# A change to a kernel

A Trainium2 kernel in raw Bass. Each change is traced through the code before it is run; then its result is given, and at the end why.

## The inputs

From the reference program:

~~~python
kernel_name = 'mk_vit_tower_d2_tok_img768_r4_24424e'
~~~

The reference program's inputs, by name, type and shape:

~~~text
x: float32 [64, 3, 64, 64]
L0_tok_ln_gamma: float32 [3840]
L0_tok_ln_beta: float32 [3840]
L0_tok_w: float32 [3840, 192]
L0_tok_b: float32 [192]
L0_attn_w_qkv: float32 [192, 576]
L0_attn_b_qkv: float32 [576]
L0_attn_scale: float32 [12]
L0_attn_w_proj: float32 [192, 192]
L0_attn_b_proj: float32 [192]
L0_ffn_gumbel_weights: float32 [3]
L0_ffn_n1l_g: float32 [192]
L0_ffn_n1l_b: float32 [192]
L0_ffn_n1s_g: float32 [192]
L0_ffn_n1s_b: float32 [192]
L0_ffn_w_qkv: float32 [192, 576]
L0_ffn_w_proj: float32 [192, 192]
L0_ffn_b_proj: float32 [192]
L0_ffn_n2l_g: float32 [192]
L0_ffn_n2l_b: float32 [192]
L0_ffn_n2s_g: float32 [192]
L0_ffn_n2s_b: float32 [192]
L0_ffn_w_fc1: float32 [192, 768]
L0_ffn_b_fc1: float32 [768]
L0_ffn_w_fc2: float32 [768, 192]
L0_ffn_b_fc2: float32 [192]
L1_attn_W_attn: float32 [576, 192]
L1_attn_W_out: float32 [192, 192]
L1_attn_lambda_q1: float32 [8]
L1_attn_lambda_k1: float32 [8]
L1_attn_lambda_q2: float32 [8]
L1_attn_lambda_k2: float32 [8]
L1_ffn_Wg: float32 [192, 4]
L1_ffn_bg: float32 [4]
L1_ffn_We: float32 [4, 192, 8]
L1_ffn_be: float32 [4, 8]
L1_ffn_W1: float32 [4, 8, 192, 768]
L1_ffn_b1: float32 [4, 8, 768]
L1_ffn_W2: float32 [4, 8, 768, 192]
L1_ffn_b2: float32 [4, 8, 192]
~~~

## The kernel

This version passes the check below. Parts that the changes do not touch are left out, as marked.

~~~python
from contextlib import ExitStack
import numpy as np
import concourse.bass as bass
from concourse import mybir
from concourse.alu_op_type import AluOpType as ALU
ACT = mybir.ActivationFunctionType
F32 = mybir.dt.float32
U32 = mybir.dt.uint32
I32 = mybir.dt.int32
F16 = mybir.dt.float16
AX_X = mybir.AxisListType.X
P = 128
# ... lines 13 to 18 left out
D = 192
# ... lines 20 to 26 left out
HID = 768
MC = HID // P
# ... lines 29 to 33 left out
BETAS, SQUARES, SQUARES_AT = 4, (5, 7), 256
NPATCH = PATCH * PATCH * NSH * NCH
KEEP = (D, D // 2, D // 3)
G, E, KG, KE = 4, 8, 2, 4
NE = G * E
EPS_LN, EPS_GATE = 1e-5, 1e-6
LAMBDA_INIT = 0.8 - 0.6 * float(np.exp(-0.3 * 12))
KSEL = KG * KE
# ... lines 42 to 50 stand in the diff
WEIGH = 4
FIRST = 16
CELL = E * E + E
PACK, PACKED = 3, (NE + 1) // 3
NEG = -1.0e30
def tower_order():
    return [
        ("tok", "T", 0), ("pixels", "T", (0, 6)), ("ln", "A", 0), ("put", "A", 0), ("xT", "A", 0), ("pixels", "T", (6, 8)), ("qk", "A", (0, 0)),
# ... lines 59 to 85 left out
        ("cT", "R", 1), ("rows", "R", (4, 8)), ("begin", "R", 1), ("table", "R", 0),
    ]
def pixel_layout():
# ... lines 89 to 91 left out
    rows = np.full((NSH, FC * FP), -1, np.int64)
    for f, (c, i, j) in enumerate(order):
        for v, (di, dj) in enumerate(moves):
# ... lines 95 to 98 left out
def attended(n, s):
    return tuple(4 * n + s - d if 0 <= s - d < 4 else None for d in range(3))
# ... lines 101 to 107 left out
def vit_tower(nc, a, out):
    ctx = ExitStack()
    with ctx:
        def sb(name, shape, dtype=F32):
            return ctx.enter_context(nc.sbuf_tensor(name, shape, dtype))
        normed_rows = nc.dram_tensor("normed_rows", (TOK + P, ROWN), F32, kind="Internal").ap()
        sems = {}
        def sem(name):
            if name not in sems:
                sems[name] = ctx.enter_context(nc.semaphore(name))
            return sems[name]
        ident = sb("ident", [P, P])
# ... lines 120 to 135 left out
        b1_sb = sb("b1_sb", [P, MC])
# ... lines 137 to 142 left out
        weights["D"] = sb("wqkvD", [HC, 2, 3 * D])
        wout = {L: sb(f"wout{L}", [HC, 2, D]) for L in "ABS"}
        wout["D"] = sb("woutD", [P, 2, D])
# ... lines 146 to 194 left out
        at = [0]
        def view(parts, n):
            v = arena[0:parts, at[0]:at[0] + n]
            at[0] += n
            return v
# ... lines 200 to 209 left out
        at[0] = 0
# ... lines 211 to 216 left out
        behind_heads = at[0]
        qbd, prob, spread_v, qk = [], [], [], []
        for n in range(2):
            at[0] = n * behind_heads
# ... lines 221 to 224 left out
            if n == 0:
                hT_large = view(P, MC * HALF).rearrange("p (m t) -> p m t", m=MC)
                assert at[0] <= behind_heads
        ptbd = [view(P, H * P).rearrange("p (h b i) -> p h b i", h=H, b=TB) for _ in range(3)]
        behind_attention = at[0]
        at[0] = behind_heads
        hT = [view(P, MC * HALF).rearrange("p (m t) -> p m t", m=MC) for _ in range(3)] + [hT_large]
        at[0] = behind_heads
# ... lines 233 to 237 left out
        earlier = view(P, (T + 1) * NE).rearrange("p (t e) -> p t e", t=T + 1)
# ... lines 239 to 244 left out
        tilecmp = view(P, NE * (T - 1)).rearrange("p (e k) -> p e k", e=NE)
        cT = view(NE, T * P).rearrange("p (t x) -> p t x", t=T)
        y = view(P, T * D).rearrange("p (t d) -> p t d", t=T)
        xrow = view(P, T * ROWN).rearrange("p (t n) -> p t n", t=T)
        padrow = view(P, ROWN)
        assert max(at[0], behind_attention) <= 24320
        at[0] = 0
# ... lines 252 to 259 stand in the diff
        mo_w2 = [w2_space[:], w2small[:, 0:W2N]] + [view(P, W2N) for _ in range(2)]
        assert at[0] <= behind_heads
        gparts = {}
        gat = 0
        for which, r_, n_ in (("G", 4, G), ("E", 4 * G, E)):
            for part, size in (("sel", r_ * n_), ("d", r_ * n_), ("mx", r_)):
                v = gwork[:, gat:gat + size]
                gparts[which, part] = v.rearrange("p (r e) -> p r e", e=n_) if part != "mx" else v
# ... lines 268 to 270 left out
        bank = [ctx.enter_context(nc.psum_tensor(f"bank{i}", [P, 512], F32)) for i in range(8)]
        full = [sem(f"bank{i}_full") for i in range(8)]
        free = [sem(f"bank{i}_free") for i in range(8)]
        uses, used = {}, [0] * 8
        turn, by_turn = {}, []
        def use(b, *key):
            uses[key] = (b, used[b])
            used[b] += 1
        def claim(*key):
            b, k = uses[key]
            if k:
                nc.tensor.wait_ge(free[b], k)
            return bank[b]
        def filled(eng, *key):
            b, k = uses[key]
            eng.wait_ge(full[b], k + 1)
            return bank[b]
        def was_read(eng, *key):
            b, k = uses[key]
            eng.wait_ge(free[b], k + 1)
        def full_of(*key):
            return full[uses[key][0]]
        def free_of(*key):
            return free[uses[key][0]]
        ORDER = tower_order()
        def plan(step, L, n):
            if step == "tok" and n == 0:
                for t in range(T):
                    use(t, "tok", t)
            elif step == "xT":
                for k in range(2):
                    use((k if n == 0 or L != "D" else 2 if n < 4 else 0), L, "xT", n, k)
            elif step == "qk":
                half, f = n
                for o in (f, 2 + f):
                    use(2 + o // 2, L, "qk", half, o)
            elif step == "V":
                for t in range(4 * n, 4 * n + 4):
                    use(t % 2, L, "V", t)
            elif step == "front":
                half, f = n
                use(2 + f, L, "score", half, f)
            elif step == "av":
                t, q, p = attended(*n)
                if t is not None:
                    turn[L, t] = len(by_turn)
                    by_turn.append((L, t))
                    use(4, L, "PT", t)
                if q is not None:
                    use(5 + turn[L, q] % 2, L, "oT", q)
                if p is not None:
                    use(7, L, "proj", p)
            elif step == "bias":
                use(7, "bias")
            elif step == "fc1":
                half, part, i = n
                for m in range(3 * part, 3 * part + 3):
                    use(m % 3, "fc1", i, m)
            elif step == "fc2":
                use(n % 3 if n < 4 else n % 2, "fc2", n)
            elif step == "heads_in":
                use(4 + n % 2, L, "qk", n)
                use(6, L, "V", n)
            elif step == "heads_out":
                use(7, L, "oT", n)
            elif step == "heads_proj":
                use(3, L, "proj", n)
            elif step == "norm":
                for q in range(*GROUPS[n]):
                    use(q % 2, "R", "xT", q)
                use(2, "logit", n)
            elif step == "places":
                use(4, "place", n)
            elif step == "counts":
# ... lines 345 to 351 stand in the diff
                for q in range(*GROUPS[n], 2):
                    use(1 + q // 2 % 2, "y0", q)
        for entry in ORDER:
            plan(*entry)
        use(3, "landed")
        moe_base = list(used)
        lots = {}
        def load(eng, lot, dst, src):
# ... lines 360 to 366 left out
        def load_expert(eng, u, e):
            one = bass.ds(e, 1)
            eng.dma_start(mo_w1[u], a["moe_w1"][one].rearrange("o p n -> p (o n)")).then_inc(sem(f"in_expert{u}"), 16)
            eng.dma_start(mo_w2[u], a["moe_w2"][one].rearrange("o p n -> p (o n)")).then_inc(sem(f"in_expert{u}"), 16)
        def expert_start(eng, e, least):
            return eng.value_load(starts[0:1, bass.ds(e, 1)], min_val=least, max_val=MAXT)
        block = ctx.enter_context(nc.Block())
        @block.sync
        def _(sp):
# ... lines 376 to 382 left out
            load(sp, "const", ident[:], a["ident"])
# ... lines 384 to 413 left out
            for g, (t0, t1) in enumerate(GROUPS):
# ... lines 415 to 423 left out
        def _(pool):
# ... lines 425 to 441 left out
            def gumbel():
# ... lines 443 to 456 left out
                for i in range(3):
                    nc.gpsimd.tensor_scalar(out=w2s[i][:], in0=w2[:, :, 0:KEEP[i]], scalar1=gum[:, i:i + 1], scalar2=None, op0=ALU.mult).then_inc(sem("small_weights"), 1)
# ... lines 459 to 469 left out
            def add_bias(L, n):
# ... lines 471 to 476 left out
                for t in range(4 * n, 4 * n + 4):
                    pool.wait_ge(sem(f"normed_{L}"), t + 1)
                    nc.gpsimd.tensor_tensor(out=res[:, t, :], in0=res[:, t, :], in1=by[:], op=ALU.add).then_inc(sem(f"biased_{L}"), 1)
            def weigh(t):
# ... lines 481 to 487 left out
                for b in range(0, H, H // WEIGH):
                    s = slice(b, b + H // WEIGH)
                    nc.gpsimd.tensor_tensor(out=o[:, s], in0=repeat(p[:, s], 3, HD), in1=repeat(v[:, s], 2, H), op=ALU.mult).then_inc(sem("D_weighed"), 1)
# ... lines 491 to 522 left out
            nc.gpsimd.tensor_tensor(out=packed[:, 1, :], in0=packed[:, 1, :], in1=packed[:, 0, :], op=ALU.add).then_inc(sem("starts_packed"), 1)
            pool.wait_ge(sem("padding_begun"), 16)
            for s in range(2):
                if s:
                    pool.wait_ge(sem("accumulated0"), 16)
                pool.indirect_dma_start(out=out, out_offset=bass.IndirectOffsetOnAxis(ap=number_u[:, 0:1], axis=0),
                                        in_=padrow[:, 0:D], in_offset=None, compute_op=ALU.add).then_inc(sem(f"accumulated{s}"), 16)
# ... lines 530 to 533 left out
            for n in range(4):
                if n:
                    pool.wait_ge(sem("rows_in"), 16 * n)
                if n >= STAGE:
                    pool.wait_ge(sem("rows_staged"), n - STAGE + 1)
                pool.indirect_dma_start(out=mo_stage[:, n % STAGE * ROWN:(n % STAGE + 1) * ROWN], out_offset=None, in_=normed_rows,
                                        in_offset=bass.IndirectOffsetOnAxis(ap=table_u[:, n:n + 1], axis=0)).then_inc(sem("rows_in"), 16)
            pool.wait_ge(sem("sums_begun"), 16 * T)
            pool.wait_ge(sem("landing_known"), 1)
            with pool.Fori(0, pairs) as pair:
                for s in range(2):
# ... lines 545 to 547 left out
                    added, result = pool.snap(pair * 16 + 16), pool.snap(i + 1)
                    pool.wait_ge(sem(f"accumulated{s}"), added)
# ... lines 550 to 554 left out
                    pool.indirect_dma_start(out=mo_stage[:, s * ROWN:(s + 1) * ROWN], out_offset=None, in_=normed_rows,
                                            in_offset=bass.IndirectOffsetOnAxis(ap=fetch_u[:, s:s + 1], axis=0)).then_inc(sem("rows_in"), 16)
# ... lines 557 to 560 left out
                    pool.indirect_dma_start(out=out, out_offset=bass.IndirectOffsetOnAxis(ap=number_u[:, s:s + 1], axis=0),
                                            in_=mo_res[:, s * D:(s + 1) * D], in_offset=None, compute_op=ALU.add).then_inc(sem(f"accumulated{s}"), 16)
            for s in range(2):
                pool.wait_ge(sem(f"accumulated{s}"), pool.snap(pairs * 16 + 16))
                pool.sem_inc(sem("adding"), 1)
            pool.wait_ge(sem("rows_in"), pool.snap(pairs * 32 + 64))
            pool.sem_inc(sem("fetching"), 1)
        @block.scalar
        def _(act):
# ... lines 570 to 573 left out
            def store_squares(n):
                act.wait_ge(sem("square_sums"), n + 1)
                nc.scalar.activation(square_rows[:, n * P:(n + 1) * P], bank[SQUARES[n]][:, SQUARES_AT:SQUARES_AT + P], ACT.Copy).then_inc(sem("square_rows"), 1)
# ... lines 577 to 581 left out
            nc.scalar.activation(beta_rows, bank[BETAS][:, 0:D], ACT.Copy, scale=1.0 / SQ).then_inc(sem("beta_rows"), 1)
# ... lines 583 to 705 left out
                    gate_exps(n)
                elif step_name == "rows":
                    number_rows(*n)
                elif step_name == "cT":
                    chosen_columns(*GROUPS[n])
                elif step_name == "begin":
                    sums_begin(*GROUPS[n])
# ... lines 713 to 725 stand in the diff
            first, end = expert_start(act, 0, 0), expert_start(act, 1, 1)
            for e in range(NE):
                after = expert_start(act, e + 2, 1) if e + 2 <= NE else None
                expert(e, first, end)
                first, end = end, after
        @block.vector
        def _(dve):
# ... lines 733 to 737 left out
            tt, ts, stt = nc.vector.tensor_tensor, nc.vector.tensor_scalar, nc.vector.scalar_tensor_tensor
            loaded(dve, "fold")
            nc.vector.tensor_copy(weff[:, :, D:D + 1], cnt.unsqueeze(2)).then_inc(sem("means_column"), 1)
            def beta_part(c):
                if c:
                    dve.wait_ge(sem("beta_step"), c)
                    ins = stt(out=betasum, in0=w5[:, c, ONPE, :], scalar=beta5[:, ONPE, c:c + 1], in1=betasum, op0=ALU.mult, op1=ALU.add)
                else:
                    ins = ts(out=betasum, in0=w5[:, c, ONPE, :], scalar1=beta5[:, ONPE, c:c + 1], scalar2=None, op0=ALU.mult)
                ins.then_inc(sem("beta_step"), 1)
            def fold_part(c):
                dve.wait_ge(sem("weff"), c + 1)
                if c:
                    dve.wait_ge(sem("fold_step"), c)
                    ins = tt(out=foldsum, in0=foldsum, in1=weff[:, c, 0:D], op=ALU.add)
# ... lines 753 to 755 left out
            for c in range(FC):
                dve.wait_ge(sem(f"in_filters{c}"), 16)
                ins = ts(out=weff[:, c, 0:D], in0=w5[:, c, 0, :], scalar1=gamma5[:, 0, c:c + 1], scalar2=None, op0=ALU.mult)
                for v in range(NSH):
                    if v:
                        ins = stt(out=weff[:, c, 0:D], in0=w5[:, c, v, :], scalar=gamma5[:, v, c:c + 1], in1=weff[:, c, 0:D], op0=ALU.mult, op1=ALU.add)
# ... lines 762 to 772 left out
            def tokenize(n):
                if n == 0:
                    filled(dve, "tok", 0)
                    filled(dve, "tok", 1)
                    nc.vector.tensor_copy(cbias[:], bank[0][:, 256:256 + D])
                    link(nc.vector.tensor_copy(colsum[:], bank[1][:, 256:256 + D]))
# ... lines 779 to 783 left out
                link(tt(out=tokst[:, s, 2:3], in0=tokst[:, s, 0:1], in1=tokst[:, s, 0:1], op=ALU.mult))
                link(tt(out=tokst[:, s, 2:3], in0=tokst[:, s, 1:2], in1=tokst[:, s, 2:3], op=ALU.subtract))
                ts(out=tokst[:, s, 2:3], in0=tokst[:, s, 2:3], scalar1=EPS_LN, scalar2=None, op0=ALU.add).then_inc(sem("tokvar"), 1)
                dve.wait_ge(sem("tokrstd"), n + 1)
                link(ts(out=tokst[:, s, 3:4], in0=tokst[:, s, 3:4], scalar1=-1.0, scalar2=None, op0=ALU.mult))
                for t in range(4 * n, 4 * n + 5):
                    if t < 4 * n + 4:
                        ps = bank[uses["tok", t][0]]
                        stt(out=tmpt[:, t % 2, :], in0=colsum[:], scalar=tokst[:, t, 0:1], in1=ps[:, 0:D], op0=ALU.mult, op1=ALU.subtract).then_inc(free_of("tok", t), 1)
                    if t > 4 * n:
                        q = t - 1
                        was_read(dve, "tok", q)
                        link(stt(out=h[:, q, :], in0=tmpt[:, q % 2, :], scalar=tokst[:, q, 3:4], in1=cbias[:], op0=ALU.mult, op1=ALU.add))
# ... lines 797 to 817 left out
            def layernorm(L, n):
                src, dst = STREAMS[L]
                dve.wait_ge(sem("ln_rstd"), ln[L, n])
                for t in range(*group(L, n)):
                    ts(out=dst[:, t, :], in0=src[:, t, :], scalar1=mv[:, t, 0:1], scalar2=rstd[:, t:t + 1],
                       op0=ALU.subtract, op1=ALU.mult).then_inc(sem(f"normed_{L}"), 1)
# ... lines 824 to 829 left out
            def softmax_front(L, n, f):
# ... lines 831 to 833 left out
                if L == "A":
                    stt(out=p, in0=sc, scalar=cols_sb[:, COL["scaleA"] + f:COL["scaleA"] + f + 1], in1=repeat(selfmask[:], 1, IB), op0=ALU.mult, op1=ALU.add).then_inc(free_of(L, "score", n, f), 1)
# ... lines 836 to 839 left out
            def softmax_back(L, n, f):
# ... lines 841 to 844 left out
                tt(out=p, in0=p, in1=repeat(srec[:, f, :], 2, NTOK), op=ALU.mult).then_inc(sem(f"{L}_probs"), 1)
            def attend(L, n, s):
                res = {"A": h, "B": z}[L]
                t, _, p = attended(n, s)
                if t is not None:
# ... lines 850 to 854 left out
                    tt(out=ptbd[k % 3], in0=repeat(src, 2, TB),
                       in1=repeat(repeat(blockmask[:], 1, H), 3, NTOK), op=ALU.mult).then_inc(free_of(L, "PT", t), 1)
                if p is not None:
                    dve.wait_ge(sem(f"biased_{L}"), p + 1)
                    ps = filled(dve, L, "proj", p)
                    tt(out=res[:, p, :], in0=ps[:, 0:D], in1=res[:, p, :], op=ALU.add).then_inc(free_of(L, "proj", p), 1)
            def add_ffn(t):
                dve.wait_ge(sem("biased_M"), t + 1)
                ps = filled(dve, "fc2", t)
                tt(out=z[:, t, :], in0=ps[:, 0:D], in1=z[:, t, :], op=ALU.add).then_inc(free_of("fc2", t), 1)
# ... lines 865 to 881 left out
            def choose_top(which, lg, R, n, k):
# ... lines 883 to 885 left out
                if which == "E":
                    cells = cmpa[:, 0:R * CELL]
                    flat = lg.rearrange("p r e -> p (r e)")
                    for w in (n // 2, n // 4, n // 8):
                        pairs = flat.rearrange("p (q s w) -> p q s w", s=2, w=w)
                        low, high = pairs[:, :, 0, :], pairs[:, :, 1, :]
# ... lines 892 to 914 left out
            def normalize_rows(n):
                dve.wait_ge(sem("ln_rstd"), ln["R", n])
                for t in range(*GROUPS[n]):
                    ts(out=xrow[:, t, 0:D], in0=h[:, t, :], scalar1=mv[:, t, 0:1], scalar2=rstd[:, t:t + 1],
                       op0=ALU.subtract, op1=ALU.mult).then_inc(sem("normed_R"), 1)
            def gates(g, t0, t1):
# ... lines 921 to 928 left out
                tt(out=lgE.rearrange("p (r g) e -> p r (g e)", r=R), in0=lg[:, :, G:G + NE], in1=repeat(route[:, G:G + NE], 1, R), op=ALU.add).then_inc(free_of("logit", g), 1)
# ... lines 930 to 943 left out
            def slots(g, t0, t1):
# ... lines 945 to 948 left out
                tt(out=mine, in0=place, in1=repeat(slot1[:], 1, R), op=ALU.add).then_inc(free_of("place", g), 1)
# ... lines 950 to 985 left out
            def number_tokens(part, c0, c1):
                ps = filled(dve, "table", part)
                link(ts(out=padding[:, c0:c1], in0=ps[:, 0:c1 - c0], scalar1=0.0, scalar2=numbers[:, 0:1], op0=ALU.is_equal, op1=ALU.mult))
                stt(out=table_u[:, c0:c1], in0=ps[:, 0:c1 - c0], scalar=float(TOK), in1=padding[:, c0:c1], op0=ALU.add, op1=ALU.add).then_inc(free_of("table", part), 1)
                was_read(dve, "table", part)
            def count_tiles():
# ... lines 992 to 997 left out
                link(nc.vector.tensor_tensor_scan(out=tiles_f[:, 2, :], data0=ones[:, 0:NE], data1=tiles_f[:, 1, :], initial=0.0, op0=ALU.mult, op1=ALU.add))
                link(nc.vector.tensor_copy(starts[:, 1:NE + 1], tiles_f[:, 2, :]))
                link(ts(out=odd, in0=starts[:, NE:NE + 1], scalar1=1, scalar2=None, op0=ALU.bitwise_and))
                link(stt(out=first_f[:, 0:NE], in0=tiles_f[:, 2, :], scalar=numbers[:, 0:1], in1=tiles_f[:, 1, :], op0=ALU.is_le, op1=ALU.mult))
                nc.vector.reduce_sum(first_f[:, NE:NE + 1], first_f[:, 0:NE], AX_X).then_inc(sem("first_tiles"), 1)
                link(tt(out=starts[:, NE:NE + 1], in0=starts[:, NE:NE + 1], in1=odd, op=ALU.add))
                link(ts(out=starts[:, NE + 1:NE + 2], in0=starts[:, NE:NE + 1], scalar1=1, scalar2=None, op0=ALU.logical_shift_right))
                nc.vector.memset(starts[:, 0:1], 0).then_inc(sem("table_ready"), 1)
            def head_scores(t):
# ... lines 1007 to 1011 left out
                tt(out=pr, in0=repeat(k, 1, H), in1=repeat(q, 2, H), op=ALU.mult).then_inc(free_of("D", "qk", t), 1)
# ... lines 1013 to 1018 left out
            def head_probs(q):
# ... lines 1020 to 1024 left out
                link(tt(out=mx, in0=mx, in1=headfac[:].rearrange("p s h -> p (s h)"), op=ALU.mult))
                link(tt(out=sc3, in0=sc3, in1=repeat(mx, 2, H), op=ALU.mult))
                if q >= 2:
                    dve.wait_ge(sem("D_weighed"), WEIGH * (q - 1))
                tt(out=peff[q % 2], in0=sc[:, 0:H * H], in1=sc[:, H * H:2 * H * H], op=ALU.add).then_inc(sem("D_probs"), 1)
            def add_heads(q):
                ps = filled(dve, "D", "proj", q)
                tt(out=h[:, q, :], in0=ps[:, 0:D], in1=h[:, q, :], op=ALU.add).then_inc(free_of("D", "proj", q), 1)
            for step_name, L, n in ORDER:
# ... lines 1034 to 1042 left out
                elif step_name == "bias":
                    loaded(dve, "small")
                    ps = filled(dve, "bias")
                    tt(out=bias["A"][:], in0=ps[:, 0:D], in1=bias["A"][:], op=ALU.add).then_inc(free_of("bias"), 1)
# ... lines 1047 to 1074 left out
                elif step_name == "table":
                    build_table()
            ps = filled(dve, "landed")
            nc.vector.tensor_copy(landed[:], ps[0:1, 0:P]).then_inc(free_of("landed"), 1)
            was_read(dve, "landed")
            link(nc.vector.tensor_copy(parity[:], iota[0:1, :]))
            link(ts(out=parity[:], in0=parity[:], scalar1=1, scalar2=None, op0=ALU.bitwise_and))
            link(tt(out=landed[:], in0=landed[:], in1=parity[:], op=ALU.add))
            link(ts(out=landed[:], in0=landed[:], scalar1=1, scalar2=None, op0=ALU.logical_shift_right))
            link(ts(out=landed[:], in0=landed[:], scalar1=16, scalar2=16, op0=ALU.mult, op1=ALU.add))
# ... lines 1085 to 1097 stand in the diff
            take_columns(0)
            stage_rows(1)
            with dve.Fori(0, NE) as e:
                first = dve.value_load(starts[0:1, bass.ds(e, 1)], min_val=0, max_val=MAXT - 1)
                end = dve.value_load(starts[0:1, bass.ds(e + 1, 1)], min_val=1, max_val=MAXT)
                with dve.Fori(first, end) as i:
                    take_columns(i + 1)
# ... lines 1105 to 1120 stand in the diff
            mm = nc.tensor.matmul
            pe.wait_ge(sem("ones_set"), 2)
            def tokens(n, c):
                pe.wait_ge(sem("weff"), c + 1)
                pe.wait_ge(sem(f"in_later{c}" if n else f"in_pixels{c}"), 16)
                for t in range(*GROUPS[n]):
                    ps = claim("tok", t) if c == 0 else bank[t]
                    at = (t - 4 * n) * P
                    mm(ps[:, 0:D + 1], xf[n][:, c, at:at + P], weff[:, c, :], start=(c == 0), stop=(c == FC - 1))
            def squares(n, c):
                pe.wait_ge(sem("squares"), squared[n, c])
                for q in range(4):
                    ins = mm(bank[SQUARES[n]][q * SQ:(q + 1) * SQ, SQUARES_AT:SQUARES_AT + P], cnt_wide[:, c, :], xsq[n][:, c, q * P:(q + 1) * P],
# ... lines 1134 to 1137 left out
            def betas(c):
                pe.wait_ge(sem(f"in_filters{c}"), 16)
                for v in range(ONPE):
                    ins = mm(bank[BETAS][v * SQ:(v + 1) * SQ, 0:D], beta_wide[:, v, c, :], w5[:, c, v, :], start=(c == 0), stop=(c == FC - 1), skip_group_check=True)
                if c == FC - 1:
                    ins.then_inc(sem("beta_sums"), 1)
            def square_columns(n):
                pe.wait_ge(sem("square_rows"), n + 1)
                for t in range(*GROUPS[n]):
                    q = (t - 4 * n) * SQ
                    mm(bank[t][:, D + 1:D + 2], square_rows[q:q + 1, n * P:(n + 1) * P], ones[q:q + 1, 0:1], start=False, stop=True, skip_group_check=True).then_inc(full_of("tok", t), 1)
            def tokenize():
# ... lines 1150 to 1157 left out
                mm(bank[0][:, 256:256 + D], ones[0:1, :], tokb[:], start=False, stop=False, skip_group_check=True)
                pe.wait_ge(sem("beta_step"), FC)
                mm(bank[0][:, 256:256 + D], ones[0:FP, :], betasum, start=False, stop=False, skip_group_check=True)
                pe.wait_ge(sem("fold_step"), FC)
                mm(bank[1][:, 256:256 + D], ones[0:FP, :], foldsum, start=False, stop=True, skip_group_check=True)
                pe.wait_ge(sem("beta_rows"), 1)
                mm(bank[0][:, 256:256 + D], ones[:], beta_rows, start=False, stop=True, skip_group_check=True)
# ... lines 1165 to 1171 left out
            def transposes(L, n):
                t0, t1 = group(L, n)
                for k in range(2):
                    ps = bank[uses[L, "xT", n, k][0]] if k and t1 - t0 == 1 else claim(L, "xT", n, k)
                    for t in range(t0, t1):
# ... lines 1177 to 1179 left out
                        ins = nc.tensor.transpose(ps[0:HC, j * P:(j + 1) * P], xn[:, t, k * HC:(k + 1) * HC], ident[:])
                    ins.then_inc(full_of(L, "xT", n, k), 1)
            def queries_keys(L, n, f):
# ... lines 1183 to 1186 left out
                for o in (f, 2 + f):
                    ps = claim(L, "qk", n, o)
                    for k in range(2):
                        ins = mm(ps[0:HC, :], W[:, k, o * HC:(o + 1) * HC], xT[:, k, n * HALF:(n + 1) * HALF], start=(k == 0), stop=(k == 1))
                    ins.then_inc(full_of(L, "qk", n, o), 1)
            def values(L, n):
# ... lines 1193 to 1196 left out
                for t in range(4 * n, 4 * n + 4):
                    ps = claim(L, "V", t)
                    for k in range(2):
                        ins = mm(ps[:, 0:D], xT[:, k, t * P:(t + 1) * P], W[:, k, 2 * D:3 * D], start=(k == 0), stop=(k == 1))
# ... lines 1201 to 1294 left out
            def logits(g, t0, t1):
                logit = claim("logit", g)
                for t in range(t0, t1 + 1):
                    if t < t1:
                        pe.wait_ge(sem("normed_R"), t + 1)
                        ps = claim("R", "xT", t)
                        for k in range(2):
                            ins = nc.tensor.transpose(ps[0:HC, k * P:(k + 1) * P], xrow[:, t, k * HC:(k + 1) * HC], ident[:])
                        ins.then_inc(full_of("R", "xT", t), 1)
                    if t > t0:
                        q = t - 1
                        was_read(pe, "R", "xT", q)
                        for k in range(2):
                            ins = mm(logit[:, (q - t0) * (G + NE):(q - t0 + 1) * (G + NE)], xT[:, k, q * P:(q + 1) * P], wr[:, k, :], start=(k == 0), stop=(k == 1))
                ins.then_inc(full_of("logit", g), 1)
            def places(g, t0, t1):
# ... lines 1311 to 1314 left out
                mm(ps[:, 0:(t1 - t0) * NE], ones[:], earlier[:, t0:t1, :], start=True, stop=False)
                mm(ps[:, 0:(t1 - t0) * NE], prefix[:], sel[:, t0:t1, :], start=False, stop=True).then_inc(full_of("place", g), 1)
            def chosen_columns(t0, t1):
                pe.wait_ge(sem("chosen"), GROUPS.index((t0, t1)) + 1)
                ps = claim("cT", t0)
                for t in range(t0, t1):
                    ins = nc.tensor.transpose(ps[0:NE, (t - t0) * P:(t - t0 + 1) * P], xrow[:, t, D:ROWN], ident[:])
                ins.then_inc(full_of("cT", t0), 1)
            def sums_begin(t0, t1):
                was_read(pe, "cT", t0)
                for t in range(t0, t1, 2):
# ... lines 1326 to 1328 left out
                    mm(ps[:, 0:2 * D], ident[:], h[:, t:t + 2, :].rearrange("p t d -> p (t d)"), start=True, stop=False)
                    for q in range(2):
                        ins = mm(ps[:, q * D:(q + 1) * D], cT[:, t + q, :], b2all[:], start=False, stop=(q == 1))
# ... lines 1332 to 1334 left out
            for step_name, L, n in ORDER:
# ... lines 1336 to 1367 left out
                elif step_name == "counts":
                    mm(claim("counts")[:, 0:NE], ones[:], earlier[:, T, :], start=True, stop=True).then_inc(full_of("counts"), 1)
                elif step_name == "table":
                    pe.wait_ge(sem("starts_packed"), 1)
                    held = [three_starts(j) for j in range(8)]
                    ps = claim("table", 0)
                    pe.wait_ge(sem("row_numbers"), T)
                    pe.wait_ge(sem("tile_hot"), 1)
                    for q in range(T * KSEL):
                        ins = mm(ps[:, 0:FIRST], row_hot[:, q // KSEL, :, q % KSEL], tile_hot[:, q, 0:FIRST], start=(q == 0), stop=(q == T * KSEL - 1))
                    ins.then_inc(full_of("table", 0), 1)
                    ps = claim("table", 1)
                    for c in range(4):
                        pe.wait_ge(sem("tile_hot"), c + 2)
                        for q in range(c * 2 * KSEL, (c + 1) * 2 * KSEL):
                            ins = mm(ps[:, 0:MAXT - FIRST], row_hot[:, q // KSEL, :, q % KSEL], tile_hot[:, q, FIRST:MAXT], start=(q == 0), stop=(q == T * KSEL - 1))
                    ins.then_inc(full_of("table", 1), 1)
                elif step_name == "cT":
                    chosen_columns(*GROUPS[n])
                elif step_name == "begin":
                    sums_begin(*GROUPS[n])
# ... lines 1389 to 1423 stand in the diff
            for e in range(NE):
                end = tile_start(e + 1)
                expert(e, first, end)
                first = end
        for k, v in lots.items():
            assert v == LOT[k], (k, v)
def kernel(**inputs):
    import concourse.bacc as bacc
    from concourse.bass_utils import run_bass_kernel_spmd
    f32 = np.float32
    i = {k: np.asarray(v) for k, v in inputs.items()}
    order, rows = pixel_layout()
    padded = np.pad(i["x"], ((0, 0), (0, 0), (1, 1), (1, 1)))
    xf = np.zeros((FC * FP, B, SIDE, SIDE), f32)
    for f, (c, r, w) in enumerate(order):
        xf[f] = padded[:, c, r + 1:r + 1 + IMG:PATCH, w + 1:w + 1 + IMG:PATCH][:, :SIDE, :SIDE]
    xf = xf.reshape(FC, FP, TOK)
    def by_shift(a):
        a = np.concatenate([a, np.zeros((1,) + a.shape[1:], a.dtype)])
        return a[rows]
    w5 = by_shift(i["L0_tok_w"]).reshape(NSH, FC, FP, D).transpose(1, 2, 0, 3)
    arr = {
        "xf": xf, "w5": w5,
        "fold": np.concatenate([by_shift(i["L0_tok_ln_gamma"]), by_shift(i["L0_tok_ln_beta"]), ((rows >= 0).sum(0) / NPATCH).astype(f32)[None]]
                               ).reshape(2 * NSH + 1, FC, FP).transpose(2, 0, 1).reshape(FP, 2 * NSH * FC + FC),
        "ident": np.eye(P, dtype=f32),
        "blockmask": (np.arange(P)[:, None] // NTOK == np.arange(TB)[None, :]).astype(f32),
        "wqkvA": i["L0_attn_w_qkv"], "woutA": i["L0_attn_w_proj"],
        "wqkvB": i["L0_ffn_w_qkv"], "woutB": i["L0_ffn_w_proj"],
        "wqkvD": i["L1_attn_W_attn"].T,
        "woutD": np.stack([i["L1_attn_W_out"].T[:P], np.tile(i["L1_attn_W_out"].T[P:], (2, 1))], 1),
        "gum": i["L0_ffn_gumbel_weights"].reshape(1, 3),
# ... lines 1456 to 1463 stand in the diff
    }
    c = np.arange(HC)
    arr["headmask"] = (c[:, None] // HD % QH == np.arange(QH)[None, :]).astype(f32)
    j = np.arange(NTOK)
    arr["selfmask"] = np.where((c % NTOK)[:, None] == j[None, :], np.where(j > 0, NEG, 0.0)[None, :], 0.0).astype(f32)
    arr["numbers"] = (np.arange(T + 1)[None, :] * P + np.arange(P)[:, None]).astype(f32)
    arr["iota"] = np.tile(np.arange(P, dtype=f32)[None], (P, 1))
    arr["slot1"] = np.tile((np.arange(NE) * SLOTS + 1.0).astype(f32)[None], (P, 1))
    arr["prefix"] = (np.arange(P)[:, None] < np.arange(P)[None, :]).astype(f32)
    arr["steps"] = np.tile((np.arange(1, T) * P).astype(f32)[None], (P, 1))
    arr["tri"] = np.tile(np.where(np.arange(E)[None, :] < np.arange(E)[:, None], 0.0, np.finfo(f32).tiny).astype(f32).reshape(1, E * E), (P, 1))
# ... lines 1475 to 1477 left out
    arr["route"] = np.concatenate([i["L1_ffn_bg"], i["L1_ffn_be"].reshape(NE)])[None]
    colv = np.zeros((HC, 26), f32)
    colv[:, 0:4] = i["L0_attn_b_qkv"][:4 * HC].reshape(4, HC).T
    for at, name in ((4, "n1l"), (8, "n1s"), (12, "n2l"), (16, "n2s")):
        colv[:, at:at + 2] = i[f"L0_ffn_{name}_g"].reshape(2, HC).T
        colv[:, at + 2:at + 4] = i[f"L0_ffn_{name}_b"].reshape(2, HC).T
    colv[:, 20:22] = np.repeat(i["L0_attn_scale"], NTOK).reshape(2, HC).T
    colv[:, 22:24] = i["L0_attn_b_qkv"][4 * HC:].reshape(2, HC).T
    arr["cols"] = colv
    nc = bacc.Bacc("TRN2", target_bir_lowering=False, num_devices=1)
    arrays = {f"in_{k}_dram": np.ascontiguousarray(v) for k, v in arr.items()}
# ... lines 1489 to 1492 left out
    return r.results[0]["out_0_dram"][:TOK].reshape(B, NTOK, D)
~~~

## The check

Each version is built for the chip and then run in the instruction-level simulator with its race detector on. The run must end, and the outputs must be finite and agree with the reference within bounds. A version can fail by a data race, a semaphore race, a deadlock, NaN or inf, wrong values, a read of memory that it has not written, or a refusal by the build. The simulator fills memory that was never written with NaN and refuses most reads of bytes that still belong to an earlier tile.

## Change 1, to the kernel above

~~~diff
--- before.py
+++ after.py
@@ -42,9 +42,12 @@
 SLOTS = TOK
 W2N = MC * D + MC
 AHEAD = 4
+CHUNKS = D // 64
+HIDDEN_DONE = tuple(m + half for m in range(MC // 2) for half in (0, MC // 2))
+COLUMNS_AT, COLUMN_BANKS = P, (2, 2 + MC // 2)
 STAGE = 2
 REST = D - P
-W1N = HID + MC // 2 * P
+W1N = MC // 2 * CHUNKS * P
 ROWN = D + NE
 MAXT = KSEL * T + NE
 GROUPS = ((0, 4), (4, 8))
@@ -252,8 +255,8 @@
         mo_hT = view(P, MC * P).rearrange("p (m t) -> p m t", m=MC)
         mo_stage = view(P, STAGE * ROWN)
         mo_gates = view(P, 4 * NE)
-        mo_x = view(P, 2 * P)
-        mo_xT = view(P, 2 * P).rearrange("p (k t) -> p k t", k=2)
+        mo_x = view(P, CHUNKS * P)
+        mo_xT = view(P, CHUNKS * P).rearrange("p (k t) -> p k t", k=CHUNKS)
         mo_res = view(P, 2 * D)
         mo_new = view(P, 4 * D)
         mo_w1 = [w1_space[:, 0:W1N], wab[:, 0:W1N]] + [view(P, W1N) for _ in range(2)]
@@ -345,7 +348,7 @@
                 use(4, "counts")
             elif step == "table":
                 use(0, "table", 0)
-                use(5, "table", 1)
+                use(7, "table", 1)
             elif step == "cT":
                 use(0, "cT", GROUPS[n][0])
             elif step == "begin":
@@ -713,13 +716,13 @@
             def expert(e, first, end):
                 u = e % AHEAD
                 if e and e + AHEAD - 1 < NE:
-                    act.wait_ge(full[0], first + moe_base[0])
+                    act.wait_ge(full[1], first + moe_base[1])
                     load_expert(act, (u + AHEAD - 1) % AHEAD, e + AHEAD - 1)
                 b1 = mo_w2[u][:, MC * D:W2N]
                 act.wait_ge(sem(f"in_expert{u}"), 32 * (e // AHEAD + 1))
                 with act.Fori(first, end) as i:
-                    act.wait_ge(full[0], i + moe_base[0])
-                    for m in range(MC):
+                    act.wait_ge(full[1], i + moe_base[1])
+                    for m in HIDDEN_DONE:
                         act.wait_ge(full[2 + m], i + (moe_base[2 + m] + 1))
                         nc.scalar.activation(mo_hT[:, m, :], bank[2 + m][:, 0:P], ACT.Gelu, bias=b1[:, m:m + 1]).then_inc(free[2 + m], 1)
             act.wait_ge(sem("table_ready"), 1)
@@ -1085,13 +1088,17 @@
             dve.sem_inc(sem("landing_known"), 1)
             def stage_rows(i):
                 dve.wait_ge(sem("rows_in"), i * 16 + 16)
-                dve.wait_ge(full[1], i + moe_base[1])
+                if not isinstance(i, int) or i:
+                    dve.wait_ge(sem("columns_full"), i)
                 nc.vector.tensor_copy(mo_gates[:, bass.ds(i % 4 * NE, NE)], mo_stage[:, bass.ds(i % STAGE * ROWN + D, NE)])
-                nc.vector.tensor_copy(mo_x[:, D:2 * P], mo_stage[:, bass.ds(i % STAGE * ROWN + P, REST)])
-                nc.vector.tensor_copy(mo_x[:, 0:D], mo_stage[:, bass.ds(i % STAGE * ROWN, D)]).then_inc(sem("rows_staged"), 1)
+                for half in range(2):
+                    ins = nc.vector.tensor_copy(mo_x.rearrange("p (k h x) -> p k h x", k=CHUNKS, h=2)[:, :, half, :], mo_stage[:, bass.ds(i % STAGE * ROWN, D)].rearrange("p (k x) -> p k x", k=CHUNKS))
+                ins.then_inc(sem("rows_staged"), 1)
             def take_columns(i):
-                dve.wait_ge(full[1], i + (moe_base[1] + 1))
-                nc.vector.tensor_copy(mo_xT.rearrange("p k t -> p (k t)"), bank[1][:, 0:2 * P]).then_inc(free[1], 1)
+                dve.wait_ge(sem("columns_full"), i + 1)
+                for r, b in zip((0, REST), COLUMN_BANKS):
+                    ins = nc.vector.tensor_copy(mo_xT[:, :, r:r + REST], bank[b][:, COLUMNS_AT:COLUMNS_AT + D].rearrange("p (k t) -> p k t", k=CHUNKS))
+                ins.then_inc(sem("columns_taken"), 1)
             dve.wait_ge(sem("table_ready"), 1)
             stage_rows(0)
             number_tokens(1, FIRST, MAXT)
@@ -1105,16 +1112,19 @@
                     stage_rows(i + 2)
                     gate, to = dve.snap(i % 4 * NE + e), dve.snap(i % 2 * D)
                     new = dve.snap(i % 4 * D)
-                    added, summing = dve.snap(i + 1), dve.snap(i + (moe_base[0] + 1))
+                    added, low, high = dve.snap(i + 1), dve.snap(i + (moe_base[0] + 1)), dve.snap(i + (moe_base[1] + 1))
                     half, tile, ahead = dve.snap(i % 2), dve.snap(i + 0), dve.snap(i + 4)
                     nc.vector.tensor_copy(fetch_u[:, bass.ds(half, 1)], table_u[:, bass.ds(ahead, 1)]).then_inc(sem("fetch_set"), 1)
-                    dve.wait_ge(full[0], summing)
+                    dve.wait_ge(full[0], low)
                     ts(out=mo_new[:, bass.ds(new, D)], in0=bank[0][:, 0:D], scalar1=mo_gates[:, bass.ds(gate, 1)], scalar2=None, op0=ALU.mult).then_inc(free[0], 1)
+                    dve.wait_ge(full[1], high)
+                    dve.wait_ge(free[0], low)
+                    stt(out=mo_new[:, bass.ds(new, D)], in0=bank[1][:, 0:D], scalar=mo_gates[:, bass.ds(gate, 1)], in1=mo_new[:, bass.ds(new, D)], op0=ALU.mult, op1=ALU.add).then_inc(free[1], 1)
                     dve.sem_inc(sem("scaling"), 1)
                     dve.wait_ge(sem("result_free"), added)
                     dve.sem_inc(sem("scaling"), 1)
                     nc.vector.tensor_copy(number_u[:, bass.ds(half, 1)], table_u[:, bass.ds(tile, 1)])
-                    dve.wait_ge(free[0], summing)
+                    dve.wait_ge(free[1], high)
                     nc.vector.tensor_copy(mo_res[:, bass.ds(to, D)], mo_new[:, bass.ds(new, D)]).then_inc(sem("result_ready"), 1)
         @block.tensor
         def _(pe):
@@ -1389,35 +1399,46 @@
             ps = claim("landed")
             pe.wait_ge(sem("first_tiles"), 1)
             mm(ps[0:1, 0:P], first_f[:, NE:NE + 1], ident[:], start=True, stop=True).then_inc(full_of("landed"), 1)
-            def transpose_rows(i):
-                pe.wait_ge(sem("rows_staged"), i + 1)
-                for k in range(2):
-                    ins = nc.tensor.transpose(bank[1][:, k * P:(k + 1) * P], mo_x[:, k * P:(k + 1) * P], ident[:])
-                ins.then_inc(full[1], 1)
+            def transpose_rows():
+                for k in range(CHUNKS):
+                    at = COLUMNS_AT + k * REST
+                    for r, b in zip((0, REST), COLUMN_BANKS):
+                        ins = nc.tensor.transpose(bank[b][:, at:at + REST], mo_x[r:r + REST, k * P:(k + 1) * P], ident[r:r + REST, r:r + REST])
+                ins.then_inc(sem("columns_full"), 1)
             held += [three_starts(j) for j in range(8, PACKED)]
             def tile_start(e):
                 v = held[e // PACK]
                 return pe.snap(v % P if e % PACK == 0 else v // P % P if e % PACK == 1 else v // (P * P))
-            pe.wait_ge(free[1], moe_base[1])
-            transpose_rows(0)
+            for b in COLUMN_BANKS:
+                pe.wait_ge(free[b], moe_base[b])
+            pe.wait_ge(sem("rows_staged"), 1)
+            transpose_rows()
             def expert(e, first, end):
                 u = e % AHEAD
                 w1e = mo_w1[u]
                 w2e = mo_w2[u][:, 0:MC * D].rearrange("p (m d) -> p m d", m=MC)
                 pe.wait_ge(sem(f"in_expert{u}"), 32 * (e // AHEAD + 1))
                 with pe.Fori(first, end) as i:
-                    pe.wait_ge(free[1], i + (moe_base[1] + 1))
-                    for m in range(MC):
-                        mm(bank[2 + m][:, 0:P], w1e[:, m * P:(m + 1) * P], mo_xT[:, 0, :], start=True, stop=False)
-                    for m in range(MC):
-                        r, c = m % 2 * REST, HID + m // 2 * P
-                        mm(bank[2 + m][:, 0:P], w1e[r:r + REST, c:c + P], mo_xT[r:r + REST, 1, :], start=False, stop=True).then_inc(full[2 + m], 1)
-                    transpose_rows(i + 1)
+                    pe.wait_ge(sem("columns_taken"), i + 1)
+                    for n in range(MC // 2):
+                        for k in range(CHUNKS):
+                            c = (n * CHUNKS + k) * P
+                            for r, m in ((0, n), (REST, n + MC // 2)):
+                                ins = mm(bank[2 + m][:, 0:P], w1e[r:r + REST, c:c + P], mo_xT[r:r + REST, k, :], start=(k == 0), stop=(k == CHUNKS - 1))
+                                if k == CHUNKS - 1:
+                                    ins.then_inc(full[2 + m], 1)
                     pe.wait_ge(free[0], i + moe_base[0])
-                    for m in range(MC):
+                    pe.wait_ge(free[1], i + moe_base[1])
+                    for n, m in enumerate(HIDDEN_DONE):
+                        if n == 1:
+                            pe.wait_ge(sem("rows_staged"), i + 2)
+                        if n == 2:
+                            transpose_rows()
                         pe.wait_ge(free[2 + m], i + (moe_base[2 + m] + 1))
-                        ins = mm(bank[0][:, 0:D], mo_hT[:, m, :], w2e[:, m, :], start=(m == 0), stop=(m == MC - 1))
-                    ins.then_inc(full[0], 1)
+                        for r, b in ((0, 0), (REST, 1)):
+                            ins = mm(bank[b][:, 0:D], mo_hT[r:r + REST, m, :], w2e[r:r + REST, m, :], start=(n == 0), stop=(n == MC - 1))
+                            if n == MC - 1:
+                                ins.then_inc(full[b], 1)
             for m in range(MC):
                 pe.wait_ge(free[2 + m], moe_base[2 + m])
             first = tile_start(0)
@@ -1456,8 +1477,7 @@
         "lamv": np.stack([i["L1_attn_lambda_q1"], i["L1_attn_lambda_k1"], i["L1_attn_lambda_q2"], i["L1_attn_lambda_k2"]])[None],
         "b1": i["L0_ffn_b_fc1"].reshape(MC, P).T, "w1": i["L0_ffn_w_fc1"], "w2": i["L0_ffn_w_fc2"],
         "wr": np.concatenate([i["L1_ffn_Wg"], i["L1_ffn_We"].transpose(1, 0, 2).reshape(D, NE)], 1),
-        "moe_w1": np.concatenate([i["L1_ffn_W1"].reshape(NE, D, HID)[:, :P],
-                                  i["L1_ffn_W1"].reshape(NE, D, HID)[:, P:].reshape(NE, REST, MC // 2, 2, P).transpose(0, 3, 1, 2, 4).reshape(NE, P, MC // 2 * P)], 2),
+        "moe_w1": i["L1_ffn_W1"].reshape(NE, CHUNKS, REST, 2, MC // 2, P).transpose(0, 3, 2, 4, 1, 5).reshape(NE, P, W1N),
         "moe_w2": np.concatenate([i["L1_ffn_W2"].reshape(NE, MC, P, D).transpose(0, 2, 1, 3).reshape(NE, P, MC * D),
                                   i["L1_ffn_b1"].reshape(NE, MC, P).transpose(0, 2, 1)], 2),
         "moe_b2": i["L1_ffn_b2"].reshape(NE, D),
~~~

### Trace

1. Hunks in order.
   - Constants: CHUNKS = 192//64 = 3, HIDDEN_DONE, COLUMNS_AT = 128, COLUMN_BANKS = (2, 5), and W1N rewritten.
   - Arena: `mo_x` and `mo_xT` go from 256 to 384 floats each.
   - Plan: table part 1 moves from bank 5 to bank 7.
   - ACT: waits move from `full[0]` to `full[1]`, and the Gelu order becomes HIDDEN_DONE.
   - DVE staging: `columns_full` and `columns_taken` replace `full[1]` and `free[1]`, and `mo_x` holds each chunk twice.
   - DVE result: two partial sums, banks 0 and 1.
   - PE: transposes by row halves into banks 2 and 5, fc1 and fc2 as 64-row halves.
   - Host: `moe_w1` is packed anew.

2. Constants. HIDDEN_DONE runs m in 0..2 and half in (0, 3), giving (0, 3, 1, 4, 2, 5), each m once. W1N was 768 + 3·128 = 1152 and is now 3·3·128 = 1152, so the weight views keep their size. REST = 64 and is assigned at module level before any use.

3. Space. The views sum to 768 + 448 + 128 + 384 + 384 + 384 + 768 + 2·1152 + 2·1158 = 7884 floats, against 7628 before. The bound `assert at[0] <= behind_heads` rests on left-out lines, so that total cannot be formed here. `hT_large` alone, 6·HALF, sits inside that area with other views. Growth is 256 floats; a small risk stays open.

4. Does the layout agree from rows to fc1? Staging writes `mo_x` column k·128 + half·64 + x from stage column k·64 + x, both [128, 3, 64]. The transpose of `mo_x[r:r+64, k*P:(k+1)*P]` is [64, 128] to [128, 64], with `ident[r:r+64, r:r+64]` on the same partitions. It lands at columns 128 + 64k of bank 2 (r = 0, tokens 0-63) or bank 5 (r = 64, tokens 64-127); k = 2 ends at 320, below 512. `take_columns` reads 128:320 as (k t) into `mo_xT[:, :, r:r+64]`, so partition half·64 + x of chunk k holds feature 64k + x for all 128 tokens.

5. Weights. The reshape is (NE, chunk, x, half, n, 128) and the transpose is (NE, half, x, n, chunk, 128). Partition is half·64 + x and column (n·3 + k)·128. The PE reads `c = (n * CHUNKS + k) * P`, with r = 0 for m = n and r = 64 for m = n + 3. Hidden index half·384 + n·128 is 128·m in both cases. Each m contracts three chunks of 64, all 192 features. The values match.

6. fc2. For every m, rows 0-63 go to bank 0 and rows 64-127 to bank 1. The start is n == 0 and the stop n == 5, in issue order 0, 3, 1, 4, 2, 5. DVE scales bank 0 by the gate, then adds bank 1 times the gate. The sum is the old product up to rounding. The `stt` has one PSUM tensor and one SBUF tensor, which is legal.

7. Do different row tiles meet in one bank? The Trainium skill's PSUM page warns that two row tiles writing one bank at once collide. fc1 row 0 writes banks 2-4 and row 64 writes banks 5-7; transposes use 2 and 5; fc2 uses 0 and 1. Each loop bank belongs to one row tile throughout. The full-row uses before the loop are closed by the `free` waits at `moe_base`.

8. Do transposes into banks 2 and 5 land on data still wanted? In trip i, n = 0 waits `free[2]` at i + base + 1 and n = 1 waits `free[5]`, both raised by ACT's Gelu; the transposes come at n = 2. Clearing has_written there touches no open sum: the open groups are in banks 0 and 1. ACT reads banks 3, 4, 6 and 7 meanwhile. The next fc1 writes bank 2 only after `columns_taken` reaches i + 2, after both DVE reads. Nothing overlaps.

9. Counts at the first trips. The PE waits `rows_staged` 1, transposes, and `columns_full` is 1. DVE `take_columns(0)` waits 1 and raises `columns_taken` to 1; `stage_rows(1)` waits `columns_full` 1 and raises `rows_staged` to 2. PE trip 0 waits `columns_taken` 1, runs fc1, waits `free[0]` and `free[1]` at base, then `rows_staged` 2, and transposes to make `columns_full` 2. DVE trip 0 takes columns at 2 and stages tile 2. With i = 5: PE needs `columns_taken` 6 and `rows_staged` 7, given by DVE trip 4; DVE trip 5 needs `columns_full` 7, from PE trip 5. After the last trip one extra transpose is taken by DVE, as `take_columns(i + 1)` asks. No cycle.

10. Could `take_columns(i + 1)` overwrite `mo_xT` under fc1 of tile i? `columns_full` is on the last transpose, issued after that fc1. The TensorE page says matmuls complete in program order, so the increment covers fc1 and both banks' transposes.

11. ACT overwrites `mo_hT` for tile i after `full[1]` at i + base[1]. That increment is on the bank-1 matmul of n = 5, the very last of fc2(i-1), so bank-0 readers are done as well. The same fact covers `load_expert`, which refills the slot of expert e-1. Waiting on `full[0]` would have left one reader open; the change avoids it.

12. DVE same-engine hazards. `ts` writes `mo_new` and raises `free[0]`; `dve.wait_ge(free[0], low)` precedes the `stt` that reads it. The `stt` raises `free[1]`, and `dve.wait_ge(free[1], high)` precedes the copy to `mo_res`. The PE refills banks 0 and 1 only after both frees of the previous tile.

13. The removed `full[1]` wait in `stage_rows(0)`. Did it guard arena bytes? `mo_x` covers floats of the heads area. DVE has passed the logits by then, and the logits follow the heads products on the PE through h and the norm. The printed lines leave no late reader of that area; left-out lines are not judged.

14. Table on bank 7. `use`, `claim`, `filled` and `free_of` all go by key, so counts move together; the PE waits `free[2 + m]` for bank 7 before the loop. The initial transposes wait `free[5]`, no longer dependent on table part 1, which comes after `stage_rows(0)`. `landed` stays on bank 3.

15. Builder points. Rearranging a `bass.ds` slice already occurs in `load_expert`, there with a Python int `e`. One more snapped register on DVE and two new semaphores are small additions.

16. Weighing: no fault found. The riskiest new access is the transposes into banks 2 and 5 in the middle of fc2, closed by `pe.wait_ge(free[2 + m], i + (moe_base[2 + m] + 1))` at n = 0 and 1 and by `columns_taken` before the next fc1. The residue is the unseen `behind_heads` and the left-out waits. The forecast is a pass.

Verdict before the run: it passes the check (chance of passing: 86 in 100).

### Result

The version passed the check. It also gave the right result on a Trainium2 chip.

## Why change 1 passed

A near version failed with a data race:

~~~text
PsumBankConflict: PSUM bank conflict (core 0): PE WRITE(bank2) and the earlier PE WRITE(bank2) both use PSUM bank 2, partitions 0-31, and nothing orders them: the earlier instruction is PE instruction #1883 and engine PE is only synchronized with PE instructions through #1882. PSUM collision: two Tensor Engine matmuls from different row tiles (stationary operands at SBUF partitions 0 and 64, tiling mode 64x128) write the same PSUM bank quadrant (partitions 0-127 and 0-127) without ordering. The PE array runs different row tiles of one tiling mode concurrently; on trn2 this is NRT error 1004 (PSUM_COLLISION) at 4 or more fp32 columns per matmul and silently wrong sums at 1-2 columns.
[cut]
~~~

From that version to this one (the hunks that bear on the fault; 4 others are left out):

~~~diff
--- before.py
+++ after.py
@@ -43,11 +43,10 @@
 W2N = MC * D + MC
 AHEAD = 4
-LOW_HIDDEN = ((0, 0), (1, 0), (2, 0), (3, 0), (0, 2), (4, 0), (5, 0), (2, 2), (4, 2))
-HIGH_HIDDEN = ((3, 1), (4, 1), (0, 1), (5, 1), (2, 1), (3, 2), (1, 1), (1, 2), (5, 2))
-HIDDEN_DONE = (0, 3, 2, 1, 4, 5)
-COLUMNS_AT, COLUMN_BANKS = P, (2, 5)
+CHUNKS = D // 64
+HIDDEN_DONE = tuple(m + half for m in range(MC // 2) for half in (0, MC // 2))
+COLUMNS_AT, COLUMN_BANKS = P, (2, 2 + MC // 2)
 STAGE = 2
 REST = D - P
-W1N = HID + MC // 2 * P
+W1N = MC // 2 * CHUNKS * P
 ROWN = D + NE
 MAXT = KSEL * T + NE
@@ -1413,10 +1414,4 @@
             pe.wait_ge(sem("rows_staged"), 1)
             transpose_rows()
-            def first_product(w1e, r, m, chunk, count):
-                c = HID + m // 2 * P if chunk == 2 else m * P
-                count[m] += 1
-                ins = mm(bank[2 + m][:, 0:P], w1e[r:r + REST, c:c + P], mo_xT[r:r + REST, chunk // 2, :], start=(count[m] == 1), stop=(count[m] == 3))
-                if count[m] == 3:
-                    ins.then_inc(full[2 + m], 1)
             def expert(e, first, end):
                 u = e % AHEAD
@@ -1426,15 +1421,18 @@
                 with pe.Fori(first, end) as i:
                     pe.wait_ge(sem("columns_taken"), i + 1)
-                    count = [0] * MC
-                    for (m, chunk), (m_high, chunk_high) in zip(LOW_HIDDEN, HIGH_HIDDEN):
-                        first_product(w1e, 0, m, chunk, count)
-                        first_product(w1e, REST, m_high, chunk_high, count)
+                    for n in range(MC // 2):
+                        for k in range(CHUNKS):
+                            c = (n * CHUNKS + k) * P
+                            for r, m in ((0, n), (REST, n + MC // 2)):
+                                ins = mm(bank[2 + m][:, 0:P], w1e[r:r + REST, c:c + P], mo_xT[r:r + REST, k, :], start=(k == 0), stop=(k == CHUNKS - 1))
+                                if k == CHUNKS - 1:
+                                    ins.then_inc(full[2 + m], 1)
                     pe.wait_ge(free[0], i + moe_base[0])
                     pe.wait_ge(free[1], i + moe_base[1])
                     for n, m in enumerate(HIDDEN_DONE):
+                        if n == 1:
+                            pe.wait_ge(sem("rows_staged"), i + 2)
                         if n == 2:
                             transpose_rows()
-                        if n == 1:
-                            pe.wait_ge(sem("rows_staged"), i + 2)
                         pe.wait_ge(free[2 + m], i + (moe_base[2 + m] + 1))
                         for r, b in ((0, 0), (REST, 1)):
~~~

The riskiest point is two 64-row matmuls, with stationary operands at SBUF partitions 0 and 64, writing one PSUM bank. The PSUM page gives the rule and the message repeats it: different row tiles may not access one bank at the same time, and software must order them.

Here `for r, m in ((0, n), (REST, n + MC // 2))` sends row 0 to m = 0, 1, 2 (banks 2 to 4) and row 64 to m = 3, 4, 5 (banks 5 to 7). All three chunks of an m stay on one row tile. The transposes keep the split, r = 0 to bank 2 and r = 64 to bank 5, and the second product uses banks 0 and 1.

This works because `mo_x` holds each chunk in both halves and `moe_w1` is packed to match, so either row half can contract all 192 features.

In the near version `LOW_HIDDEN` holds (0, 0) and (0, 2) on row 0, while `HIGH_HIDDEN` holds (0, 1) on row 64; all three write bank 2. The message reports two unordered PE writes to bank 2 from partitions 0 and 64. The pair is likely (0, 0) and (0, 1), which the message does not name. Other m mixed row tiles in the same way.

The trace in hindsight. The forecast was right. Step 7 decided it: it lists the banks per row tile, quotes the skill rule, and finds that no loop bank is shared. Steps 4 and 5 explain why the split still contracts all 192 features. Step 8 closes the transposes with `free[2]` and `free[5]`. The recounted numbers hold, among them 7884 and 7628 floats, column 320, and `columns_taken` 6 with `rows_staged` 7 at i = 5. Steps 3 and 13 rested on left-out lines; the passing run settles that `behind_heads` was large enough and that the checker found no late reader of that area.

To carry over. When a contraction is split into row halves that run in one tiling mode, list for every PSUM bank quadrant which row tiles write it, and check that each quadrant keeps one row tile or that a wait or an explicit drain orders the two.
